# A change to a kernel

A Trainium2 kernel in raw Bass. Each change is traced through the code before it is run; then its result is given, and at the end why.

## The inputs

From the reference program:

~~~python
kernel_name = 'mk_seq_postln_d1_jaxref_r4_5e6651'
_drawn_inputs = setup_inputs
def setup_inputs(seed: int=0):
    np.random.seed(seed)
    _w = jnp.asarray
    def _L0_attn_setup():
        import math
        import jax, jax.numpy as jnp
        import numpy as np
        B, S, DIM, HEADS = (1, 512, 256, 16)
        HEAD_DIM = DIM // HEADS
        key = jax.random.key(seed)
        ks = jax.random.split(key, 6)
        scale = DIM ** (-0.5)
        x = jax.random.normal(ks[0], (B, S, DIM), jnp.float32)
        wq = jax.random.normal(ks[1], (DIM, DIM), jnp.float32) * scale
        wk = jax.random.normal(ks[2], (DIM, DIM), jnp.float32) * scale
        wv = jax.random.normal(ks[3], (DIM, DIM), jnp.float32) * scale
        wo = jax.random.normal(ks[4], (DIM, DIM), jnp.float32) * scale
        pope_bias = -jax.random.uniform(ks[5], (HEADS, HEAD_DIM), jnp.float32) * 3.0
        return {'x': x, 'wq': wq, 'wk': wk, 'wv': wv, 'wo': wo, 'pope_bias': pope_bias}
    _L0_attn_in = _L0_attn_setup()
    def _L0_ffn_setup():
        import math
        import jax, jax.numpy as jnp
        import numpy as np
        D_MODEL = 256
        D_HIDDEN = 1024
        N_EXPERTS = 8
        TOP_K = 2
        CAPACITY_FACTOR = 1.25
        key = jax.random.key(seed)
        ks = jax.random.split(key, 8)
        s = 0.02
        x = jax.random.normal(ks[0], (4, 512, D_MODEL), dtype=jnp.float32)
        router_w = jax.random.normal(ks[1], (D_MODEL, N_EXPERTS), dtype=jnp.float32) * s
        router_b = jnp.zeros((N_EXPERTS,), dtype=jnp.float32)
        w1 = jax.random.normal(ks[2], (N_EXPERTS, D_MODEL, D_HIDDEN), dtype=jnp.float32) * s
        b1 = jnp.zeros((N_EXPERTS, D_HIDDEN), dtype=jnp.float32)
        w2 = jax.random.normal(ks[3], (N_EXPERTS, D_HIDDEN, D_MODEL), dtype=jnp.float32) * s
        b2 = jnp.zeros((N_EXPERTS, D_MODEL), dtype=jnp.float32)
        return {'x': x, 'router_w': router_w, 'router_b': router_b, 'w1': w1, 'b1': b1, 'w2': w2, 'b2': b2}
    _L0_ffn_in = _L0_ffn_setup()
    _d = {'L0_attn_x': _L0_attn_in['x'], 'L0_attn_wq': _L0_attn_in['wq'], 'L0_attn_wk': _L0_attn_in['wk'], 'L0_attn_wv': _L0_attn_in['wv'], 'L0_attn_wo': _L0_attn_in['wo'], 'L0_attn_pope_bias': _L0_attn_in['pope_bias'], 'L0_ffn_router_w': _L0_ffn_in['router_w'], 'L0_ffn_router_b': _L0_ffn_in['router_b'], 'L0_ffn_w1': _L0_ffn_in['w1'], 'L0_ffn_b1': _L0_ffn_in['b1'], 'L0_ffn_w2': _L0_ffn_in['w2'], 'L0_ffn_b2': _L0_ffn_in['b2']}
    _x0 = _d['L0_attn_x']
    _d['L0_attn_x'] = jax.random.normal(jax.random.fold_in(jax.random.key(seed), 1), (4, 1024, 256), dtype=_x0.dtype)
    del _x0
    return _d
def setup_inputs(seed=0):
    import zlib
    import numpy as np
    out = dict(_drawn_inputs(seed))
    spreads = {'L0_ffn_router_b': (0.0, 0.473), 'L0_ffn_b1': (0.0, 0.8), 'L0_ffn_b2': (0.0, 0.4)}
    factors = {}
    for name, (base, spread) in spreads.items():
        noise = np.random.default_rng([zlib.crc32(name.encode()), seed]).standard_normal(out[name].shape)
        drawn = base * np.exp(spread * noise) if base else spread * noise
        out[name] = jnp.asarray(drawn.astype(out[name].dtype))
    for name, factor in factors.items():
        out[name] = (out[name] * factor).astype(out[name].dtype)
    return out
~~~

## The kernel

This version passes the check below. Parts that the changes do not touch are left out, as marked.

~~~python
from contextlib import ExitStack
import concourse.bass as bass
from concourse import mybir
F32 = mybir.dt.float32
F32R = mybir.dt.float32r
BF16 = mybir.dt.bfloat16
I32 = mybir.dt.int32
ALU = mybir.AluOpType
ACT = mybir.ActivationFunctionType
AX = mybir.AxisListType
P = 128
BATCH, SEQ, DIM, HEADS = 4, 1024, 256, 16
HD = DIM // HEADS
EXPERTS, HIDDEN = 8, 1024
# ... lines 15 to 19 left out
KC = DIM // P
TB = SEQ // P
GH = 4
GROUPS = HEADS // GH
HALF = SEQ // 2
# ... lines 25 to 31 left out
HK = HIDDEN // P
CH = CAP // 2
GATES = DIM
TOKEN = DIM + EXPERTS
WIDE = TOKEN + 1
OOB = 2 * SLOTS
def misc_schedule():
# ... lines 39 to 51 left out
    for b in range(BATCH - 1):
        s0 = STEPS * GROUPS * b
        for i in range(4):
            put(s0 + (22, 30, 38, 46)[i], ("qk", 2 * b + 2, i))
            put(s0 + (54, 62, 70, 78)[i], ("qk", 2 * b + 3, i))
        for i in range(TB):
            put(s0 + (33, 34, 35, 41, 42, 43, 49, 50)[i], ("v", b + 1, i))
        for c, s in ((2 * b + 2, s0 + 56), (2 * b + 3, s0 + 84)):
            put(s, ("norms", c))
# ... lines 61 to 82 left out
def build(nc, x_d, xT_d, wq_d, wk_d, wv_d, wo_d, bias_d, wr_d, br_d, w1_d, b1_d, w2_d, b2_d,
          trig_d, ident_d, tri_d, blocks_d, rev_d, base_d, blank_d, number_d, wop_d, woz_d, tile_d, out):
# ... lines 85 to 92 left out
    split_d = nc.dram_tensor("split_scratch", (2, BATCH, 2, HEADS, 2 * HD, SEQ), F32).ap()
    disp_d = nc.dram_tensor("dispatched", (SLOTS, WIDE), F32).ap()
    sum_d = nc.dram_tensor("sum_scratch", (TOKENS + CAP, DIM), F32).ap()
    with ExitStack() as both:
        sb2 = lambda name, shape, dt=F32: both.enter_context(nc.sbuf_tensor(name, shape, dt))
        ident = sb2("ident", [P, P])
        area_k = sb2("area_k", [P, KC * 2 * SEQ])
        area_q = sb2("area_q", [P, 2, 2, SEQ], F32R)
        area_s = sb2("area_s", [P, 2 * 2 * 2 * HALF], F32R)
        areas = (area_k, area_q, area_s)
        attention(nc, jobs, soft_at, number, first, last, x_d, xT_d, wq_d, wk_d, wv_d, wo_d, bias_d, wr_d,
                  br_d, trig_d, ident_d, tri_d, blocks_d, rev_d, base_d, blank_d, number_d, wop_d, woz_d, w1_d,
                  w2_d, split_d, disp_d, sum_d, ident, areas)
# ... lines 106 to 113 left out
def attention(nc, jobs, soft_at, number, first, last, x_d, xT_d, wq_d, wk_d, wv_d, wo_d, bias_d, wr_d, br_d,
              trig_d, ident_d, tri_d, blocks_d, rev_d, base_d, blank_d, number_d, wop_d, woz_d, w1_d, w2_d,
              split_d, disp_d, sum_d, ident, areas):
    with ExitStack() as ctx:
        sb = lambda name, shape, dt=F32: ctx.enter_context(nc.sbuf_tensor(name, shape, dt))
        sem = lambda name: ctx.enter_context(nc.semaphore(name))
        area_k, area_q, area_s = areas
        qtrig = sb("qtrig", [P, 2, SEQ])[:]
        ktrig = area_k[:].rearrange("p (k t n) -> p k t n", k=KC, t=2)
        raw1, raw2, w1s, w2s = weight_views(areas)
        wqk = sb("wqk", [P, 2, KC, DIM])
        wv = sb("wv", [P, KC, TOKEN])
# ... lines 126 to 128 left out
        wr = sb("wr", [P, KC, EXPERTS])
# ... lines 130 to 133 left out
        square = sb("square", [P, 4, HALF], BF16)
# ... lines 135 to 138 left out
        ang = sb("ang", [P, 6, KC])
        xT = sb("xT", [P, KC, SEQ])[:]
        raws = [sb(f"raw{i}", [P, HALF]) for i in range(2)]
        softs = [sb(f"soft{i}", [P, HALF]) for i in range(2)]
        embs = [sb(f"emb{i}", [P, 2, HALF]) for i in range(2)]
        split = [area_s[:, 4 * HALF * i:4 * HALF * (i + 1)].rearrange("p (s t n) -> p s t n", s=2, t=2)
# ... lines 145 to 148 left out
        stacks = [area_q[:], sb("stacks1", [P, 2, 2, SEQ], F32R)[:]]
        qst, kst = [[stack[:, qk] for stack in stacks] for qk in range(2)]
        row_ones = sb("row_ones", [P, P], F32R)
        row_maxs = [sb(f"row_max{i}", [P, SEQ], F32R) for i in range(2)]
        val = [sb(f"val{i}", [P, TB, HEADS, HD + 1]) for i in range(2)]
        NPB, NSB = 4, 3
        prob = [sb(f"prob{i}", [P, 2 * HALF]) for i in range(NPB)]
        oraw = sb("oraw", [P, HALF])
        oden = sb("oden", [P, HALF])
        tri_f, blocks_f = oraw[:, 0:P], oraw[:, P:2 * P]
        onorm = sb("onorm", [P, HALF])
        aTs = [sb(f"aT{i}", [P, KC, SEQ]) for i in range(2)]
# ... lines 161 to 168 left out
        before = sb("before", [P, EXPERTS], BF16)
        scatter_idx = sb("scatter_idx", [P, 2, TB], I32)
        gmax = sb("gmax", [P, 2 * GH * TB])
        gneg = sb("gneg", [P, GH * TB])
        grow = sb("grow", [GH * TB, P], F32R)
        spsum = [ctx.enter_context(nc.psum_tensor(f"spsum{i}", [P, 2, HALF], F32)) for i in range(NSB)]
        opsum = ctx.enter_context(nc.psum_tensor("opsum", [P, HALF], F32))
        misc = ctx.enter_context(nc.psum_tensor("misc", [P, HALF], F32))
        s_bias, s_krow = sem("s_bias"), sem("s_krow")
        s_wv = sem("s_wv")
# ... lines 179 to 185 stand in the diff
        s_blank, s_w0, s_whi = sem("s_blank"), sem("s_w0"), sem("s_whi")
        s_chain = sem("s_chain")
        s_actchain = sem("s_actchain")
        s_angle, s_sin = sem("s_angle"), sem("s_sin")
# ... lines 190 to 196 stand in the diff
        s_fill = [sem(f"s_fill{i}") for i in range(2)]
        s_score, s_exp, s_pv = sem("s_score"), sem("s_exp"), sem("s_pv")
        s_ofree, s_norm, s_aT, s_last = sem("s_ofree"), sem("s_onorm"), sem("s_aT"), sem("s_last_tile")
        s_scaled, s_cross = sem("s_scaled"), [sem(f"s_cross{n}") for n in range(2)]
# ... lines 201 to 204 left out
        GEN = 2 * GH * TB
# ... lines 206 to 209 left out
        banks = [misc, *(b[:, n, :] for b in spsum for n in range(2))]
        def bank(job):
            n = number[job]
            if n < early:
                kind, _, i = (*job, 0)[:3]
                if (kind, i) == ("v", TB - 1):
                    return opsum
                return banks[{"qk": i, "v": (4, 5, 6, 0, 1, 4, 5)[i % 7], "norms": 2, "count": 3}[kind]]
            return banks[(n - late) % len(banks)] if n >= late else misc
        def last_bank(t):
            n = t - TB // 2
            return spsum[(2, 0)[n // 2]][:, n % 2, :]
        def jobs_at(s):
# ... lines 223 to 228 stand in the diff
            return softplus_at(s - 1)
        def sums_at(s, part):
            if s in [NSTEP - n * TB + (1, 1, 2)[part] for n in (1, 2)]:
                return s // TB - 1
            s -= (2, 3, 5)[part]
# ... lines 234 to 244 left out
            return None
        def filled(eng, grp):
            if grp == NG - 1:
                for n in range(2):
# ... lines 249 to 261 stand in the diff
            eng.wait_ge(s_hi, u + 1)
            eng.wait_ge(s_split, u + 1)
            for part in range(2):
                eng.dma_start(split_d[qk, b, part, 8 * ct:8 * ct + 8, :, HALF * half:HALF * (half + 1)]
                              .rearrange("h (d t) n -> (h d) t n", t=2),
                              split[u % 2][:, part].bitcast(F32)
                              ).then_inc(s_store[i] if c else s_first[i], 16)
        def write_x1(eng, u, done):
            b, t0, t1 = UNITS[u]
            eng.wait_ge(s_x1, rows_ready[u + 1])
            eng.dma_start(sum_d[b * SEQ + P * t0:b * SEQ + P * t1].rearrange("(t p) d -> p t d", p=P),
                          ress[b % 2][:, t0:t1, 0:DIM]).then_inc(done, 16)
        @block.sync
        def _(sp):
            sp.dma_start(ang[:, 0, :], bias_d).then_inc(s_bias, 16)
# ... lines 277 to 284 stand in the diff
            sp.dma_start(tri_f[:], tri_d).then_inc(s_const, 16)
            sp.dma_start(blocks_f[:], blocks_d).then_inc(s_const, 16)
            sp.dma_start(ident[:], ident_d).then_inc(s_const, 16)
            sp.dma_start(woT[:, :, 0:DIM], wo_d).then_inc(s_const, 16)
            sp.dma_start(br[:], br_d.to_broadcast((P, EXPERTS))).then_inc(s_const, 16)
            sp.dma_start(blank[:], blank_d).then_inc(s_blank, 16)
            sp.dma_start(rev[:].rearrange("p t e -> p (t e)"), rev_d).then_inc(s_const, 16)
# ... lines 292 to 306 stand in the diff
                    stored(sp, grp // 2, i)
                if grp >= 2:
                    sp.wait_ge(s_score, 2 * STEPS * (grp - 1))
                for qk in range(2):
                    for part in range(2):
                        sp.dma_start(stacks[par][:, qk, part].bitcast(F32),
                                     split_d[qk, b, part, h0:h0 + GH].rearrange("h r n -> (h r) n")
                                     ).then_inc(s_fill[par], 16)
                add_maxima(grp)
            def fill_crossed():
                grp, par = NG - 1, (NG - 1) % 2
                b, h0 = grp // GROUPS, GH * (grp % GROUPS)
                for i in range(4):
                    stored(sp, grp // 2, i)
                sp.wait_ge(s_score, 2 * STEPS * (grp - 1))
                for n in range(2):
                    cols = slice(HALF * n, HALF * (n + 1))
                    for qk in range(2):
                        for part in range(2):
                            sp.dma_start(stacks[par][:, qk, part, cols].bitcast(F32),
                                         split_d[qk, b, part, h0:h0 + GH, :, cols].rearrange("h r n -> (h r) n")
                                         ).then_inc(s_cross[n], 16)
                add_maxima(grp)
            def add_maxima(grp):
                sp.wait_ge(s_flag, grp // 2 + 1)
                flag = sp.value_load(flags[0:1, grp // 2:grp // 2 + 1], min_val=0, max_val=P)
                with sp.If(flag > 0):
                    sp.wait_ge(g_free, (GEN + 2) * (grp + 1))
                    for j in range(GH):
                        sp.dma_start(row_maxs[grp % 2][ROWS * j:ROWS * j + 1].bitcast(F32),
                                     grow[TB * j:TB * (j + 1)].bitcast(F32)).then_inc(g_row, 16)
                with sp.Else():
                    sp.sem_inc(g_row, 16 * GH)
            def gather_heads(blk):
# ... lines 341 to 343 left out
                if b >= 2 and blk % (2 * GROUPS) == 0:
                    sp.wait_ge(s_full, number["tile", b - 2, TB - 1] + 1)
                for j in range(GH):
# ... lines 347 to 356 stand in the diff
                b = grp // GROUPS
                if grp == NG - 2:
                    fill_crossed()
# ... lines 360 to 366 left out
                if grp % GROUPS == 0 and b < BATCH - 1:
                    sp.wait_ge(s_full, number["qk", 2 * b + 1, 3] + 1)
# ... lines 369 to 374 left out
                if grp == NG - 1:
                    sp.wait_ge(s_hi, NG * 2)
# ... lines 377 to 384 left out
        def _(pool):
            pool.memset(row_ones[:].bitcast(F32), 1.0).then_inc(s_krow, 1)
            for i in range(2):
                pool.memset(val[i][:, :, :, HD:HD + 1], 1.0)
# ... lines 389 to 393 left out
            def clear_slots():
                pool.wait_ge(s_blank, 16)
                pool.dma_start(disp_d.rearrange("(t p) d -> p t d", p=P),
                               blank[:].unsqueeze(1).to_broadcast((P, SLOTS // P, WIDE))
                               ).then_inc(s_zero, 16)
                pool.dma_start(sum_d[TOKENS:].rearrange("(t p) d -> p t d", p=P),
                               blank[:, 0:DIM].unsqueeze(1).to_broadcast((P, ST, DIM))
                               ).then_inc(s_zero, 16)
            def split_rest(c, i):
                u = 4 * c + i
                raw = raws[u % 2]
                pool.wait_ge(s_raw, u + 1)
                pool.wait_ge(s_full, number["norms", c - 1] + 1)
                pool.tensor_tensor(square[:, i], raw[:], raw[:], ALU.mult).then_inc(s_square, 1)
                pool.wait_ge(s_hi, u + 1)
                pool.tensor_tensor(split[u % 2][:, 1], embs[u % 2][:], split[u % 2][:, 0].bitcast(F32),
                                   ALU.subtract).then_inc(s_split, 1)
                store(pool, c, i)
# ... lines 412 to 433 left out
                        scatter_rows(u, t, k)
            def normalise(blk):
                if blk:
# ... lines 437 to 442 stand in the diff
                if s == 12:
                    clear_slots()
                if (blk := sums_at(s, 2)) is not None:
# ... lines 446 to 458 left out
        def _(act):
# ... lines 460 to 462 left out
                ins.then_inc(s_actchain, 1)
                act.wait_ge(s_actchain, done[0])
            act.wait_ge(s_angle, 1)
# ... lines 466 to 476 stand in the diff
                chained(act.activation(soft[:], soft[:], ACT.Exp, scale=-1.0 if u < 4 else 1.0))
                act.activation(soft[:], soft[:], ACT.Ln, bias=1.0).then_inc(s_soft, 1)
            def first_square(u):
                act.wait_ge(s_raw, u + 1)
                act.activation(square[:, u], raw_of(u)[:], ACT.Square).then_inc(s_square, 1)
            def first_values(i):
                act.wait_ge(s_full, number["v", 0, i] + 1)
                act.wait_ge(s_clear, 1)
                src = bank(("v", 0, i))
                act.copy(xlog[:, 0, i], src[:, DIM:TOKEN])
# ... lines 487 to 510 stand in the diff
                chained(act.activation(lnt[:, 1, t0:t1], lnt[:, 0, t0:t1], ACT.Ln))
                act.activation(lnt[:, 2, t0:t1], lnt[:, 1, t0:t1], ACT.Exp, scale=-0.5).then_inc(s_rstd, 1)
            def weight_halves():
                act.wait_ge(s_w0, 32)
                for i in range(4):
                    stored(act, NG // 2 - 1, i)
                act.copy(w1s[:, 0], raw1).then_inc(s_whi, 1)
                act.wait_ge(s_score, 2 * (NSTEP - TB))
                act.copy(w2s[:, 0], raw2).then_inc(s_whi, 1)
# ... lines 520 to 524 left out
            for s in range(last + 1):
                if s < NSTEP:
                    for u in (2 * s, 2 * s + 1):
# ... lines 528 to 530 left out
                        act.activation(prob[u % NPB][:], spsum[u % NSB][:].rearrange("p a n -> p (a n)"),
                                       ACT.Exp, scale=HD ** -0.5).then_inc(s_exp, 1)
                for u in softplus_at(s):
                    softplus(u)
# ... lines 535 to 549 left out
        def _(pe):
            def begin(job):
                n, kind, i = number[job], job[0], job[-1]
                if n >= late:
                    pe.wait_ge(s_free, max(n - len(banks) + 1, late))
# ... lines 555 to 560 left out
                elif kind in ("norms", "count"):
                    pe.wait_ge(s_free, 3 if kind == "norms" else 4)
# ... lines 563 to 567 left out
            def run(job):
                kind, c, i = (*job, 0)[:3]
                misc = bank(job)
                begin(job)
                if kind == "qk":
                    ct, qk, half = c % KC, i % 2, i // 2
                    pe.wait_ge(s_wqk[qk], 16)
                    x_loaded(c // KC, half)
                    for k in range(KC):
                        ins = pe.matmul(misc[:], wqk[:, qk, k, P * ct:P * (ct + 1)],
                                        xT[:, k, HALF * half:HALF * (half + 1)],
                                        start=k == 0, stop=k == KC - 1)
                elif kind == "v":
                    pe.wait_ge(s_wv, 16)
                    pe.wait_ge(s_centred, 1)
                    x_loaded(c, i // (TB // 2))
                    for k in range(KC):
                        ins = pe.matmul(misc[:, 0:TOKEN], xT[:, k, P * i:P * (i + 1)], wv[:, k, :],
                                        start=k == 0, stop=k == KC - 1)
                elif kind == "norms":
# ... lines 588 to 595 left out
                elif kind == "fold":
                    pe.wait_ge(s_wop, 32)
                    for k in range(KC + 1):
                        for d in range(KC):
                            ins = pe.matmul(misc[:, EXPERTS * k:EXPERTS * (k + 1)], wop[:, d, P * k:P * (k + 1)],
                                            wv[:, d, DIM:], start=d == 0, stop=d == KC - 1)
                elif kind == "tile":
                    b = UNITS[c][0]
                    pe.wait_ge(s_aT, 16 * GH * (2 * GROUPS * (b + 1) if b < BATCH - 1 else 2 * NG - 2))
# ... lines 605 to 607 left out
                elif kind == "place":
# ... lines 609 to 612 left out
                    for t in range(t0, t1 - 1):
                        pe.matmul(pos[:, t - t0 + 1:, :], ones[:],
                                  mask[:, t:t + 1, :].to_broadcast((P, t1 - 1 - t, EXPERTS)),
                                  start=False, stop=False)
                    ins = pe.matmul(pos, ones[:],
                                    before[:].unsqueeze(1).to_broadcast((P, t1 - t0, EXPERTS)),
                                    start=False, stop=True)
                ins.then_inc(s_full, 1)
            def group(grp, shifted):
# ... lines 622 to 626 left out
                    for g in groups:
                        row_maxima(g, s0)
                else:
                    for g in groups:
# ... lines 631 to 637 stand in the diff
                        filled(pe, 0)
                    if s == NSTEP - 3 * TB and not shifted:
                        pe.wait_ge(s_cross[0], 64)
                    if s == NSTEP - 3 * TB + TB // 2 and not shifted:
# ... lines 642 to 661 left out
            def row_maxima(grp, s0):
# ... lines 663 to 666 left out
                for j in range(GH):
                    rows = slice(ROWS * j, ROWS * (j + 1))
                    for t in range(TB):
                        for half in range(2):
# ... lines 671 to 673 left out
                            for i, (a, b) in enumerate(TERMS):
                                ins = pe.matmul(misc[:], qst[par][rows, a, P * t:P * (t + 1)],
                                                kst[par][rows, b, HALF * half:HALF * (half + 1)],
# ... lines 677 to 679 left out
                pe.transpose(misc[0:GH * TB, 0:P], gneg[:], ident[:]).then_inc(g_full, 1)
                pe.wait_ge(g_row, 16 * GH * (grp + 1))
                pe.wait_ge(s_krow, 1)
            def scores(s, shifted):
                (grp, qh), kt = ORDER[s // TB], s % TB
                par = grp % 2
                cols = slice(HALF * qh, HALF * (qh + 1))
                for i, (a, b) in enumerate(TERMS):
                    for j in range(GH):
                        rows, u = slice(ROWS * j, ROWS * (j + 1)), 2 * s + j // 2
                        if i == 0 and j % 2 == 0 and u >= NSB:
                            pe.wait_ge(s_exp, u - NSB + 1)
                        ins = pe.matmul(spsum[u % NSB][:, j % 2, :], kst[par][rows, a, P * kt:P * (kt + 1)],
                                        qst[par][rows, b, cols], start=i == 0,
# ... lines 694 to 696 left out
                if shifted:
                    for j in range(GH):
                        u = 2 * s + j // 2
                        ins = pe.matmul(spsum[u % NSB][:, j % 2, :], row_ones[ROWS * j:ROWS * j + 1],
                                        row_maxs[par][ROWS * j:ROWS * j + 1, cols], start=False, stop=True)
                        if j % 2 == 1:
                            ins.then_inc(s_score, 1)
            def values(s):
                (grp, _), kt = ORDER[s // TB], s % TB
                b, h0 = grp // GROUPS, GH * (grp % GROUPS)
# ... lines 707 to 711 left out
                for j in range(GH):
                    ins = pe.matmul(opsum[32 * j:32 * j + HD + 1, :], val[b % 2][:, kt, h0 + j, :],
                                    prob[(2 * s + j // 2) % NPB][:, HALF * (j % 2):HALF * (j % 2 + 1)],
                                    start=kt == 0, stop=kt == TB - 1)
                ins.then_inc(s_pv, 1)
            def last_tokens(t):
                tok = slice(P * t, P * (t + 1))
                pe.wait_ge(s_aT, 16 * GH * (2 * NG - 4))
# ... lines 720 to 722 left out
            def last_heads(t):
                if t > TB // 2:
                    last_tokens(t)
                pe.wait_ge(s_aT, 16 * GH * (2 * NG - 1))
                tok = slice(P * t, P * (t + 1))
                pe.matmul(last_bank(t)[:, 0:TOKEN], aTs[1][0:P // 2, 1, tok], woT[0:P // 2, 1, :],
                          start=False, stop=False)
            def last_group(t):
                n = t - TB // 2
                pe.wait_ge(s_norm, 2 * NG + n // 2)
                pe.matmul(last_bank(t)[:, 0:TOKEN], onorm[:, P * n:P * (n + 1)], woz[:], start=False, stop=True
# ... lines 734 to 745 stand in the diff
                            filled(pe, s // STEPS)
                        choose(s // STEPS)
                    continue
                if s == NSTEP:
# ... lines 750 to 770 left out
        def _(dve):
            links = [0]
            def link(ins):
                links[0] += 1
                ins.then_inc(s_chain, 1)
                dve.wait_ge(s_chain, links[0])
            counts = {}
            def tell(ins, s):
                counts[s.name] = counts.get(s.name, 0) + 1
                ins.then_inc(s, 1)
                dve.wait_ge(s, counts[s.name])
            dve.wait_ge(s_bias, 16)
            link(dve.tensor_scalar(ang[:, 1, :], ang[:, 0, :], -2 * PI, 0.0, ALU.max, ALU.min))
# ... lines 784 to 792 stand in the diff
            link(dve.tensor_scalar(ang[:, 4, :], ang[:, 4, :], -1.0, None, ALU.mult))
            def key_angles(ct, cols):
                cosb, sinb, nsinb = ang[:, 4, ct:ct + 1], ang[:, 5, ct:ct + 1], ang[:, 3, ct:ct + 1]
                for t, first_factor in ((0, nsinb), (1, sinb)):
                    link(dve.tensor_scalar(ktrig[:, ct, t, cols], qtrig[:, 1 - t, cols], first_factor, None,
                                           ALU.mult))
                    link(dve.scalar_tensor_tensor(ktrig[:, ct, t, cols], qtrig[:, t, cols], cosb,
# ... lines 800 to 806 stand in the diff
            def first_product(u):
                qk, half = u % 2, u // 2
                table = ktrig[:, 0] if qk else qtrig
# ... lines 810 to 851 stand in the diff
                u = 4 * c + i
                raw, soft = raws[u % 2], softs[u % 2]
                dve.wait_ge(s_soft, u + 1)
                tell(dve.scalar_tensor_tensor(raw[:], raw[:], 0.0, soft[:], ALU.max, ALU.add), s_raw)
                encode(c, i)
            def encode(c, i):
                ct, qk, half = c % KC, i % 2, i // 2
                u = 4 * c + i
                raw = raw_of(u)
                table, emb = qtrig if qk == 0 else ktrig[:, ct], embs[u % 2]
                if u >= 2:
                    dve.wait_ge(s_split, u - 1)
                link(dve.tensor_tensor(emb[:], raw[:].unsqueeze(1).to_broadcast((P, 2, HALF)),
                                       table[:, :, HALF * half:HALF * (half + 1)], ALU.mult))
            def round_high(u):
                if u >= 2:
                    v = u - 2
                    stored(dve, v // 4, v % 4)
                tell(dve.tensor_copy(split[u % 2][:, 0], embs[u % 2][:]), s_hi)
            def read_out(job):
                kind, c, i = (*job, 0)[:3]
                misc = bank(job)
                dve.wait_ge(s_full, number[job] + 1)
                if kind == "qk":
                    u = 4 * c + i
                    raw, soft = raws[u % 2], softs[u % 2]
                    if u >= 2:
                        dve.wait_ge(s_square, u - 1)
                    tell(dve.tensor_copy(raw[:], misc[:]), s_free)
                    tell(dve.scalar_tensor_tensor(soft[:], raw[:], -1.0, raw[:], ALU.mult, ALU.min), s_abs)
                elif kind == "v":
                    link(dve.tensor_copy(xlog[:, c % 2, i], misc[:, DIM:TOKEN]))
                    tell(dve.tensor_copy(val[c % 2][:, i, :, 0:HD],
                                         misc[:, 0:DIM].rearrange("p (h d) -> p h d", h=HEADS)), s_free)
                elif kind == "norms":
                    tell(dve.tensor_reduce(tops[:], misc[:], AX.X, ALU.max), s_top)
                    tell(dve.memset(pairs[:], 0.0), s_free)
                elif kind == "count":
                    tell(dve.tensor_copy(pairs[:], misc[0:1, 0:P]), s_free)
                    top, row = pairs[:, 0:P // 2], pairs[:, P // 2:]
                    link(dve.tensor_tensor(top, top, row, ALU.max))
                    link(dve.tensor_tensor(row[:, 0:P // 4], top[:, 0:P // 4], top[:, P // 4:], ALU.mult))
                    link(dve.tensor_reduce(row[:, P // 4:P // 4 + 1], row[:, 0:P // 4], AX.X, ALU.max))
                    tell(dve.tensor_scalar(flags[0:1, c:c + 1], row[:, P // 4:P // 4 + 1],
                                           BOUND ** 2 * HD, None, ALU.is_gt), s_flag)
                elif kind == "fold":
                    link(dve.tensor_copy(woz[:, DIM:], misc[:, KC * EXPERTS:(KC + 1) * EXPERTS]))
                    tell(dve.tensor_copy(woT[:, :, DIM:], misc[:, 0:KC * EXPERTS].rearrange(
                        "p (k e) -> p k e", k=KC)), s_free)
                elif kind == "tile":
                    b, t0, t1 = UNITS[c]
                    res = ress[b % 2]
                    if i == t0:
                        dve.wait_ge(s_res, 16 * (b + 1))
                    link(dve.tensor_tensor(rt[:, 2, i], misc[:, DIM:TOKEN], xlog[:, b % 2, i], ALU.add))
                    tell(dve.tensor_tensor(res[:, i, 0:DIM], misc[:, 0:DIM], res[:, i, 0:DIM], ALU.add), s_free)
                    link(dve.bn_stats(stats[:, i, :], res[:, i, 0:DIM]))
                    link(dve.bn_aggr(mv[:, i, :], stats[:, i, :]))
                    if i + 1 == t1:
                        tell(dve.tensor_scalar(lnt[:, 0, t0:t1], mv[:, t0:t1, 1], EPS, None, ALU.add), s_var)
                elif kind == "place":
                    _, t0, t1 = UNITS[c]
                    slots(c, misc[:, 0:(t1 - t0) * EXPERTS].rearrange("p (t e) -> p t e", e=EXPERTS))
            def wide(a, n):
                return a.unsqueeze(2).to_broadcast((P, n, EXPERTS))
            def logits(t0, t1):
                T, n = slice(t0, t1), t1 - t0
                link(dve.tensor_tensor(rt[:, 0, T], rt[:, 2, T], wide(lnt[:, 4, T], n), ALU.mult))
                link(dve.tensor_tensor(rt[:, 0, T], rt[:, 0, T],
                                       br[:].unsqueeze(1).to_broadcast((P, n, EXPERTS)), ALU.add))
                link(dve.tensor_reduce(rs[:, 0, T], rt[:, 0, T], AX.X, ALU.max))
                tell(dve.tensor_tensor(rt[:, 1, T], rt[:, 0, T], wide(rs[:, 0, T], n), ALU.subtract),
                     s_logit)
            def last_outputs():
# ... lines 926 to 928 left out
                link(dve.stream_shuffle(oden[:], opsum[:], [HD] * 32))
                dve.wait_ge(s_aT, 16 * GH * blk)
                for half in range(2):
                    cols = slice(HALF // 2 * half, HALF // 2 * (half + 1))
                    link(dve.reciprocal(oden[:, cols], oden[:, cols]))
                    tell(dve.tensor_tensor(onorm[:, cols], opsum[:, cols], oden[:, cols], ALU.mult), s_norm)
            def last_unit():
                u = len(UNITS) - 1
                b, t0, t1 = UNITS[u]
                T = slice(t0, t1)
                link(dve.tensor_copy(ress[b % 2][:, T, TOKEN], token_no[:, TB * b + t0:TB * b + t1]))
                for t in range(t0, t1):
# ... lines 941 to 943 left out
                    link(dve.tensor_tensor(rt[:, 2, t], last_bank(t)[:, DIM:TOKEN], xlog[:, b % 2, t], ALU.add))
                tell(dve.tensor_scalar(lnt[:, 0, T], mv[:, T, 1], EPS, None, ALU.add), s_var)
                dve.wait_ge(s_rstd, u + 1)
                newton(dve, link, lnt[:, :, T])
                tell(dve.scalar_tensor_tensor(rs[:, 7, T], mv[:, T, 0], -1.0, lnt[:, 4, T], ALU.mult, ALU.mult),
# ... lines 949 to 958 left out
            def norm_pair(u, i):
                t0, res = UNITS[u][1] + 2 * i, ress[UNITS[u][0] % 2]
                for t in (t0, t0 + 1):
                    ins = dve.tensor_scalar(res[:, t, 0:DIM], res[:, t, 0:DIM], mv[:, t, 0:1],
                                            lnt[:, 4, t:t + 1], ALU.subtract, ALU.mult)
                    if t == t0:
                        link(ins)
                tell(ins, s_x1)
            def top_two(u):
                b, t0, t1 = UNITS[u]
                T, n = slice(t0, t1), t1 - t0
                below = rt[:, 1, T]
                for k in range(2):
                    pick = rt[:, 4 + k, T]
                    if k == 0:
                        link(dve.scalar_tensor_tensor(rt[:, 7, T], below, 0.0, rev[:, T], ALU.is_equal, ALU.mult))
                    else:
                        link(dve.tensor_reduce(rs[:, 4, T], rt[:, 3, T], AX.X, ALU.max))
                        link(dve.tensor_tensor(rt[:, 7, T], rt[:, 3, T], wide(rs[:, 4, T], n), ALU.is_equal))
                        link(dve.tensor_tensor(rt[:, 7, T], rt[:, 7, T], rev[:, T], ALU.mult))
# ... lines 979 to 1016 left out
            def general_maxima(grp):
                dve.wait_ge(s_flag, grp // 2 + 1)
                flag = dve.value_load(flags[0:1, grp // 2:grp // 2 + 1], min_val=0, max_val=P)
                with dve.If(flag > 0):
# ... lines 1021 to 1028 left out
                    dve.tensor_copy(grow[:], misc[0:GH * TB, 0:P]).then_inc(g_free, 1)
# ... lines 1030 to 1075 left out
def experts(nc, w1_d, b1_d, w2_d, b2_d, tile_d, disp_d, sum_d, ident, areas, out):
    with ExitStack() as ctx:
        sb = lambda name, shape, dt=F32: ctx.enter_context(nc.sbuf_tensor(name, shape, dt))
        sem = lambda name: ctx.enter_context(nc.semaphore(name))
# ... lines 1080 to 1169 left out
        def _(pool):
            for e in range(EXPERTS):
# ... lines 1172 to 1174 left out
                for t in range(ST):
                    pool.wait_ge(s_eo, ST * e + t + 1)
                    pool.indirect_dma_start(
                        sum_d, bass.IndirectOffsetOnAxis(ap=add_idx[e % 2][:, t:t + 1], axis=0),
                        eo[e % 2][:, t, :], None, bounds_check=TOKENS + CAP - 1,
                        compute_op=ALU.add).then_inc(s_add, 16)
# ... lines 1181 to 1238 left out
        def _(act):
            def first_half(e):
# ... lines 1241 to 1243 left out
                act.copy(w1s[e % 2][:, 0], raw1).then_inc(s_w1hi, 1)
            def second_half(e):
# ... lines 1246 to 1248 left out
                act.copy(w2s[e % 2][:, 0], raw2).then_inc(s_w2hi, 1)
# ... lines 1250 to 1290 left out
        def _(dve):
            links = [0]
            def link(ins):
                links[0] += 1
                ins.then_inc(s_chain, 1)
                dve.wait_ge(s_chain, links[0])
            def turned(e, t):
# ... lines 1298 to 1305 left out
                dve.tensor_tensor(lo, src, hi.bitcast(F32), ALU.subtract).then_inc(s_turned, 1)
            def remainder(e, t):
                k = t % KC
                if t < KC:
                    dve.wait_ge(s_w1hi, e)
                    dve.tensor_tensor(w1s[e % 2][:, 1, k], raw1[:, k], w1s[e % 2][:, 0, k].bitcast(F32),
                                      ALU.subtract).then_inc(s_w1lo, 1)
                elif t < 2 * KC:
                    part = slice(HK // KC * k, HK // KC * (k + 1))
# ... lines 1315 to 1318 left out
            def index(e):
# ... lines 1320 to 1331 left out
                dve.tensor_tensor(add_idx[e % 2][:], extra[:], token, ALU.add).then_inc(s_index, 1)
# ... lines 1333 to 1335 left out
            for e in range(EXPERTS):
                for m in range(HK):
# ... lines 1338 to 1343 left out
                    dve.tensor_tensor(hids[:, 1, m], hraw[n % NH][:], hids[:, 0, m].bitcast(F32),
                                      ALU.subtract).then_inc(s_hid, 1)
# ... lines 1346 to 1372 left out
            def scale_and_shift(n):
# ... lines 1374 to 1376 left out
                dve.scalar_tensor_tensor(lnt[b][:, 5, t0:t1], mv[:, b, t0:t1, 0], -1.0,
                                         lnt[b][:, 4, t0:t1], ALU.mult, ALU.mult).then_inc(s_shift, 1)
# ... lines 1379 to 1433 left out
~~~

## The check

Each version is built for the chip and then run in the instruction-level simulator with its race detector on. The run must end, and the outputs must be finite and agree with the reference within bounds. A version can fail by a data race, a semaphore race, a deadlock, NaN or inf, wrong values, a read of memory that it has not written, or a refusal by the build. The simulator fills memory that was never written with NaN and refuses most reads of bytes that still belong to an earlier tile.

## Change 1, to the kernel above

~~~diff
--- before.py
+++ after.py
@@ -179,7 +179,7 @@
         s_wqk, s_trig, s_xfirst = [[sem(f"{n}{i}") for i in range(2)] for n in ("s_wqk", "s_trig", "s_xfirst")]
         s_vcopy = sem("s_vcopy")
         s_setup, s_clear, s_sums = sem("s_setup"), sem("s_clear"), sem("s_sums")
-        s_emb, s_late = sem("s_emb"), sem("s_late_angles")
+        s_emb = sem("s_emb")
         s_wr, s_mean, s_centred = sem("s_wr"), sem("s_mean"), sem("s_centred")
         s_raw, s_hi = sem("s_raw"), sem("s_hi")
         s_const, s_wop, s_xT, s_res, s_zero = sem("s_const"), sem("s_wop"), sem("s_xT"), sem("s_res"), sem("s_zero")
@@ -190,7 +190,7 @@
         s_full, s_free = sem("s_misc_full"), sem("s_misc_free")
         s_abs, s_soft = sem("s_abs"), sem("s_soft")
         s_split = sem("s_split")
-        s_half = sem("s_half")
+        s_direct = [sem(f"s_direct{i}") for i in range(4)]
         s_first = [sem(f"s_first{i}") for i in range(4)]
         s_store = [sem(f"s_store{i}") for i in range(4)]
         s_square, s_top, s_flag = sem("s_square"), sem("s_top"), sem("s_flag")
@@ -223,6 +223,8 @@
             return jobs.get(s, ())
         def raw_of(u):
             return (oden, onorm)[u - 2] if u in (2, 3) else raws[u % 2]
+        def soft_of(u):
+            return prob[u - 2][:, 0:HALF] if u in (2, 3) else softs[u % 2]
         def softplus_at(s):
             return [u for u in sorted(soft_at) if soft_at[u] == s]
         def splits_at(s):
@@ -249,13 +251,16 @@
                     eng.wait_ge(s_cross[n], 64)
                 return
             if grp == 0:
-                eng.wait_ge(s_half, 64)
-            eng.wait_ge(s_fill[grp % 2], 64 * (grp // 2 + 1))
+                for i in range(4):
+                    eng.wait_ge(s_direct[i], 64)
+                return
+            eng.wait_ge(s_fill[grp % 2], 64 * ((grp + 1) // 2))
         def stored(eng, c, i):
             if c:
                 eng.wait_ge(s_store[i], 32 * c)
             else:
                 eng.wait_ge(s_first[i], 32)
+                eng.wait_ge(s_direct[i], 64)
         def store(eng, c, i):
             b, ct, qk, half = c // KC, c % KC, i % 2, i // 2
             u = 4 * c + i
@@ -277,8 +282,8 @@
             sp.dma_start(wqk[:, 0], wq_d).then_inc(s_wqk[0], 16)
             sp.dma_start(xT[:, :, 0:HALF], xT_d[0][:, :, 0:HALF]).then_inc(s_xfirst[0], 16)
             sp.dma_start(wqk[:, 1], wk_d).then_inc(s_wqk[1], 16)
+            sp.dma_start(qtrig[:, :, 0:HALF], trig_d[:, :, 0:HALF]).then_inc(s_trig[0], 16)
             sp.dma_start(wr[:], wr_d).then_inc(s_wr, 16)
-            sp.dma_start(qtrig[:, :, 0:HALF], trig_d[:, :, 0:HALF]).then_inc(s_trig[0], 16)
             sp.dma_start(xT[:, :, HALF:], xT_d[0][:, :, HALF:]).then_inc(s_xfirst[1], 16)
             sp.dma_start(qtrig[:, :, HALF:], trig_d[:, :, HALF:]).then_inc(s_trig[1], 16)
             sp.dma_start(wv[:, :, 0:DIM], wv_d).then_inc(s_wv, 16)
@@ -292,15 +297,13 @@
             sp.dma_start(token_no[:], number_d).then_inc(s_const, 16)
             sp.dma_start(slot_base[:].rearrange("p t e -> p (t e)"), base_d).then_inc(s_const, 16)
             sp.dma_start(ress[0][:, :, 0:DIM], x_d[0]).then_inc(s_res, 16)
-            def fill_half(n):
-                for i in (2 * n, 2 * n + 1):
-                    stored(sp, 0, i)
-                cols = slice(HALF * n, HALF * (n + 1))
-                for qk in range(2):
-                    for part in range(2):
-                        sp.dma_start(stacks[0][:, qk, part, cols].bitcast(F32),
-                                     split_d[qk, 0, part, 0:GH, :, cols].rearrange("h r n -> (h r) n")
-                                     ).then_inc(s_fill[0] if n else s_half, 16)
+            def fill_direct(i):
+                qk, cols = i % 2, slice(HALF * (i // 2), HALF * (i // 2 + 1))
+                for part, ready in ((0, s_hi), (1, s_split)):
+                    sp.wait_ge(ready, i + 1)
+                    for t in range(2):
+                        sp.dma_start(stacks[0][t:P:2, qk, part, cols].bitcast(F32),
+                                     split[i % 2][0:GH * HD, part, t].bitcast(F32)).then_inc(s_direct[i], 16)
             def fill(grp):
                 b, h0, par = grp // GROUPS, GH * (grp % GROUPS), grp % 2
                 for i in range(4):
@@ -347,10 +350,8 @@
                     r = (g % 2) * GH * HD + HD * j
                     sp.dma_start(aTs[b % 2][r:r + HD, g // 2, HALF * qh:HALF * (qh + 1)],
                                  onorm[32 * j:32 * j + HD, :]).then_inc(s_aT, 16)
-            for n in range(2):
-                store(sp, 0, 2 * n)
-                store(sp, 0, 2 * n + 1)
-                fill_half(n)
+            for i in range(4):
+                fill_direct(i)
             add_maxima(0)
             fill(1)
             for grp in range(NG):
@@ -437,6 +438,8 @@
                     pool.wait_ge(s_aT, 16 * GH * blk)
                 pool.wait_ge(s_sums, 2 * blk + 2)
                 pool.tensor_tensor(onorm[:], oraw[:], oden[:], ALU.mult).then_inc(s_norm, 1)
+            for i in range(4):
+                store(pool, 0, i)
             for s in range(last + 1):
                 for u in splits_at(s):
                     split_rest(u // 4, u % 4)
@@ -466,11 +469,9 @@
             act.activation(ang[:, 3:5, :], ang[:, 1:3, :], ACT.Sin).then_inc(s_sin, 1)
             act.preload_act_table_set("natural_log_exp_and_others")
             def softplus(u):
-                soft = softs[u % 2]
+                soft = soft_of(u)
                 if u < 4:
                     act.wait_ge(s_full, number["qk", 0, u] + 1)
-                    if u >= 2:
-                        act.wait_ge(s_raw, u - 1)
                     chained(act.activation(soft[:], bank(("qk", 0, u))[:], ACT.Abs))
                 else:
                     act.wait_ge(s_abs, u - 3)
@@ -487,24 +488,18 @@
                 act.copy(val[0][:, i, :, 0:HD], src[:, 0:DIM].rearrange("p (h d) -> p h d", h=HEADS)
                          ).then_inc(s_vcopy, 1)
             def first_batch():
-                softplus(0)
-                softplus(1)
-                first_square(0)
-                softplus(2)
-                first_square(1)
-                softplus(3)
-                first_values(0)
-                first_values(1)
-                first_square(2)
-                first_square(3)
-                act.wait_ge(s_trig[1], 16)
-                for t in range(2):
-                    act.mul(ktrig[:, 0, t, HALF:], qtrig[:, 1 - t, HALF:], ang[:, (3, 5)[t], 0:1]).then_inc(s_late, 1)
+                for u in range(4):
+                    softplus(u)
                 act.wait_ge(s_emb, 1)
+                act.copy(split[0][:, 0], embs[0][:]).then_inc(s_hi, 1)
+                for u in range(4):
+                    first_square(u)
+                for i in range(TB):
+                    first_values(i)
+                act.wait_ge(s_emb, 2)
                 stored(act, 0, 0)
+                act.wait_ge(s_hi, 2)
                 act.copy(split[0][:, 0], embs[0][:]).then_inc(s_hi, 1)
-                for i in range(2, TB):
-                    first_values(i)
             def rstd_guess(u):
                 _, t0, t1 = UNITS[u]
                 act.wait_ge(s_var, u + 1)
@@ -631,7 +626,8 @@
                         pe.sem_inc(g_full, GEN + 1)
                 if grp == 0 and not shifted:
                     idle_products(pe, banks[3][:, 0:P], ident, 5)
-                    pe.wait_ge(s_half, 64)
+                    pe.wait_ge(s_direct[0], 64)
+                    pe.wait_ge(s_direct[1], 64)
                     pe.wait_ge(s_vcopy, TB)
                 for s in range(s0, s0 + STEPS * len(groups)):
                     if s == TB // 2 and not shifted:
@@ -734,12 +730,15 @@
                           ).then_inc(s_last, 1)
             pe.wait_ge(s_krow, 1)
             idle_products(pe, spsum[2][:, 1, 0:P], row_ones[:].bitcast(F32), 13)
-            pe.wait_ge(s_wr, 16)
-            for k in range(KC):
-                ins = pe.matmul(opsum[:, 0:EXPERTS], row_ones[:].bitcast(F32), wr[:, k, :],
-                                start=k == 0, stop=k == KC - 1)
-            ins.then_inc(s_mean, 1)
+            def column_means():
+                pe.wait_ge(s_wr, 16)
+                for k in range(KC):
+                    ins = pe.matmul(banks[6][:, 0:EXPERTS], row_ones[:].bitcast(F32), wr[:, k, :],
+                                    start=k == 0, stop=k == KC - 1)
+                ins.then_inc(s_mean, 1)
             for s in range(first, last + 1):
+                if s == -6:
+                    column_means()
                 if 0 <= s < NSTEP:
                     if s % STEPS == 0 and s < NSTEP - STEPS:
                         if s:
@@ -784,9 +783,6 @@
             link(dve.tensor_scalar(ang[:, 1, :], ang[:, 1, :], PI, None, ALU.add))
             link(dve.scalar_tensor_tensor(ang[:, 2, :], ang[:, 1, :], -1.0, ang[:, 1, :], ALU.mult, ALU.min))
             tell(dve.tensor_scalar(ang[:, 2, :], ang[:, 2, :], PI / 2, None, ALU.add), s_angle)
-            dve.wait_ge(s_mean, 1)
-            tell(dve.scalar_tensor_tensor(wv[:, :, DIM:], opsum[:, 0:EXPERTS].unsqueeze(1).to_broadcast(
-                (P, KC, EXPERTS)), -1.0 / DIM, wr[:], ALU.mult, ALU.add), s_centred)
             link(dve.memset(opsum[:], 0.0))
             dve.wait_ge(s_sin, 1)
             link(dve.tensor_scalar(ang[:, 5, :], ang[:, 3, :], -1.0, None, ALU.mult))
@@ -800,7 +796,7 @@
                                                   ktrig[:, ct, t, cols], ALU.mult, ALU.add))
             def first_raw(u):
                 dve.wait_ge(s_soft, u + 1)
-                tell(dve.scalar_tensor_tensor(raw_of(u)[:], bank(("qk", 0, u))[:], 0.0, softs[u % 2][:],
+                tell(dve.scalar_tensor_tensor(raw_of(u)[:], bank(("qk", 0, u))[:], 0.0, soft_of(u)[:],
                                               ALU.max, ALU.add), s_raw)
                 dve.sem_inc(s_free, 1)
                 counts[s_free.name] = counts.get(s_free.name, 0) + 1
@@ -810,42 +806,41 @@
                 tell(dve.tensor_tensor(embs[u % 2][:], raw_of(u)[:].unsqueeze(1).to_broadcast((P, 2, HALF)),
                                        table[:, :, HALF * half:HALF * (half + 1)], ALU.mult), s_emb)
             def first_rest(u):
-                if u == 2:
-                    dve.wait_ge(s_hi, 3)
-                    counts[s_hi.name] = 3
+                if u in (0, 2):
+                    dve.wait_ge(s_hi, u + 1)
+                    counts[s_hi.name] = u + 1
                 else:
-                    stored(dve, 0, 1)
+                    if u == 3:
+                        stored(dve, 0, 1)
                     tell(dve.tensor_copy(split[u % 2][:, 0], embs[u % 2][:]), s_hi)
                 tell(dve.tensor_tensor(split[u % 2][:, 1], embs[u % 2][:], split[u % 2][:, 0].bitcast(F32),
                                        ALU.subtract), s_split)
-            def late_angles(t):
-                dve.wait_ge(s_late, t + 1)
-                link(dve.scalar_tensor_tensor(ktrig[:, 0, t, HALF:], qtrig[:, t, HALF:], ang[:, 4, 0:1],
-                                              ktrig[:, 0, t, HALF:], ALU.mult, ALU.add))
-            def first_split(u):
-                encode(0, u)
-                round_high(u)
-                tell(dve.tensor_tensor(split[u % 2][:, 1], embs[u % 2][:], split[u % 2][:, 0].bitcast(F32),
-                                       ALU.subtract), s_split)
+            def centre():
+                dve.wait_ge(s_mean, 1)
+                tell(dve.scalar_tensor_tensor(wv[:, :, DIM:], banks[6][:, 0:EXPERTS].unsqueeze(1).to_broadcast(
+                    (P, KC, EXPERTS)), -1.0 / DIM, wr[:], ALU.mult, ALU.add), s_centred)
             def first_batch():
                 dve.wait_ge(s_trig[0], 16)
                 key_angles(0, slice(0, HALF))
-                for u in (0, 1):
-                    first_raw(u)
-                    first_split(u)
-                for u in (2, 3):
-                    first_raw(u)
+                first_raw(0)
+                first_product(0)
+                centre()
+                first_raw(1)
+                first_product(1)
+                first_raw(2)
+                first_raw(3)
+                first_rest(0)
+                first_rest(1)
+                read_out(("norms", 0))
                 dve.wait_ge(s_trig[1], 16)
                 first_product(2)
-                read_out(("norms", 0))
-                late_angles(0)
                 read_out(("count", 0))
-                first_rest(2)
-                late_angles(1)
+                key_angles(0, slice(HALF, SEQ))
                 dve.wait_ge(s_vcopy, TB)
                 dve.sem_inc(s_free, TB)
                 counts[s_free.name] += TB
                 first_product(3)
+                first_rest(2)
                 first_rest(3)
                 dve.wait_ge(s_setup, 1)
             def split_unit(c, i):
~~~

### Trace

1. Hunks in order.
- `s_late` is dropped, and `s_half` is replaced by four `s_direct[i]`.
- `soft_of(u)` puts units 2 and 3 in `prob[0]` and `prob[1]`, columns 0:512.
- `filled` and `stored` get new thresholds.
- The `wr` and first `qtrig` loads swap places on SP.
- `fill_half` becomes `fill_direct`, SBUF `split` to SBUF `stacks[0]`.
- SP's start loop runs `fill_direct(i)`, and the stores of unit set 0 move to Pool.
- ACT `softplus` loses its `s_raw` wait for u >= 2, and ACT `first_batch` is reordered with new `s_emb` and `s_hi` waits.
- PE waits on `s_direct[0]` and `s_direct[1]`. The router mean moves to `banks[6]`, issued at s == -6.
- DVE moves the centring to `centre()`, drops `late_angles` and `first_split`, and makes units 0 and 1 use `first_product` and `first_rest`.

2. Does `fill_direct` put rows in the right places? The DRAM route maps split partition (h d) and index t to row 2d+t of head h, so the stack row is 32h+2d+t = 2(16h+d)+t. The new copy sends partition p in 0:64 to row `t:P:2`, which is 2p+t. There are 64 rows on both sides and 512 columns of four bytes. The partition step sits in dim 0, where the DMA queues take the partition. Each i has 2 parts x 2 t = 4 DMAs x 16 = 64, matching every `s_direct[i]` wait. Closed.

3. `filled` counts. Group 0 no longer adds to `s_fill[0]`. Group 1 waits 64*(2//2)=64 on `s_fill[1]`. Group 2 waits 64*(3//2)=64 on `s_fill[0]`, its first fill. Group 3 waits 128 and group 4 waits 128, each the second fill of its parity. These agree with `fill`'s four DMAs.

4. PE starts group 0 after `s_direct[0]` and `s_direct[1]`: query and key columns 0:512. Key tiles 0 to 3 with the first query half need only those. At TB//2 = 4, `filled(pe, 0)` waits for all four. Closed.

5. Is `prob[0]` as softplus storage safe? ACT writes it in `softplus(2)`, and `first_raw(2)` reads it after `s_soft` reaches 3. The first Exp into it needs `s_score`, hence `s_direct[1]`, hence `s_hi` = 2 from `first_rest(1)`, which DVE issues after `first_raw(2)` and `first_raw(3)` have been waited for by `tell`. The dropped `s_raw` wait protected `softs[0]` and `softs[1]`, which units 2 and 3 no longer touch. Closed.

6. `banks[6]` is `spsum[2][:, 1]`. PE writes the means there after its own idle products. DVE reads after `s_mean`. The next printed user is v job 2, which waits `s_centred` >= 1, after DVE's read. The `opsum` memset is linked before `centre()`, so v job 7 into `opsum` follows it too. Whether any v job stands before s == -6 depends on the omitted schedule lines; it is not guessed at.

7. `s_hi` counts. ACT posts 1 for unit 0. DVE `first_rest(0)` waits 1, then `first_rest(1)` posts 2. ACT waits 2 before posting its second copy, giving 3. DVE `first_rest(2)` waits 3 and sets the count to 3, then `first_rest(3)` posts 4. Increments by the two engines are ordered. `s_split` goes 1, 2, 3, 4 on DVE alone.

8. `s_emb` counts. `first_product(u)` ends in `tell(..., s_emb)` for every u, and `tell` posts one. The new DVE order is `first_product(0)` giving 1, `first_product(1)` giving 2, `first_product(2)` giving 3 and `first_product(3)` giving 4. In the earlier version only units 2 and 3 used it, so ACT's wait of 1 meant unit 2. ACT now has:
`act.wait_ge(s_emb, 1)` then `act.copy(split[0][:, 0], embs[0][:])`, which is unit 0, correct;
`act.wait_ge(s_emb, 2)`, `stored(act, 0, 0)`, `act.wait_ge(s_hi, 2)`, then the same copy, meant for unit 2.
The value 2 is met by unit 1's product into `embs[1]`. Does it cover unit 2's write of `embs[0]`? Not by itself.

9. Can another wait supply that order? `stored(act, 0, 0)` needs `s_first[0]` >= 32 and `s_direct[0]` >= 64; both come from DMAs of unit 0, gated by `s_hi` 1 and `s_split` 1. `s_hi` >= 2 comes from `first_rest(1)`. On DVE, `first_rest(1)` is followed by `read_out(("norms", 0))`, `dve.wait_ge(s_trig[1], 16)` and only then `first_product(2)`. All those conditions are therefore posted before unit 2's product.

10. Can `first_values(i)` supply it? They wait `s_full` for v jobs and `s_clear`. The v jobs wait `s_wv`, `s_centred` and the x halves. Banks 0 and 1 are freed by `first_raw`, the reuse of 4 and 5 by ACT's own copies, and 6 and `opsum` by the DVE work ahead of `s_centred` (step 6), as far as printed. If the norms and count jobs precede them on PE, count needs `tops`, read out before `first_product(2)`, and the printed wait is `s_free` 4, reached at `first_raw(3)`. The only `s_free` post after the product is count's readout, which none of these banks needs. Part of `begin` is left out, so an accidental wait there stays possible. ACT also lost its `s_trig[1]` wait, and that would not cover the product anyway.

11. Consequence: the DVE write of `embs[0]` in `first_product(2)` and the ACT read of `embs[0]` are unordered. If ACT runs first, `split[0][:, 0]` gets unit 0's high part again; DVE's remainder for unit 2 then compensates only to F32R precision. The reverse hazard, unit 0's copy against unit 2's write, is closed by `first_rest(0)` waiting `s_hi` 1.

12. Remaining places. The `split[0]` rewrite for unit 2 waits for both store and direct copies through `stored`. DVE's `split[1]` rewrite waits `stored(dve, 0, 1)`. Pool's stores of units 0 to 3 wait `s_hi` and `s_split`, which need only units' own progress and earlier stores, so no cycle: unit 2 needs store 0, unit 3 needs store 1. `key_angles` for the second half runs on DVE before `first_product(3)` reads it, with links.

13. The weight falls on step 8: a threshold of 2 where the third product is the one read, with no other printed order. The forecast is a data race on `embs[0]` between ACT's copy and DVE's product; wrong values would be a later and less certain symptom.

Verdict before the run: it fails with a data race (chance of passing: 7 in 100).

### Result

The version failed with a data race.

~~~text
RaceCondition: Single-core race (core 0)
READ(emb0) without proper synchronization with prior op WRITE(emb0) which is DVE instruction #24, but this READ is only synchronized with DVE instructions through #20.
Prior Instruction I-19634 : DVE TensorTensor wait:S[s_trig1]>=16 out=[dt.float32@emb0_set:[[1024, 128], [1, 1024]]] in=[dt.float32@oden_set:[[512, 128], [0, 2], [1, 512]], dt.float32@qtrig_set+512:[[2048, 128], [1024, 2], [1, 512]]] op=AluOpType.mult  update:S[s_emb]++1
Current Instruction I-1450 : ACT TensorCopy wait:S[s_hi]>=2 out=[dt.float32r@area_s_set:[[4096, 128], [1, 1024]]] in=[dt.float32@emb0_set:[[1024, 128], [1, 1024]]]  update:S[s_hi]++1
~~~

## Trying a fix

Step 8 found this fault. The message's READ(emb0) is ACT's second copy from `embs[0]`; the prior WRITE(emb0), DVE #24, is `first_product(2)`, reading `oden`. ACT's waits reach only DVE #20. Unit 2's product is the third `s_emb` post, so the threshold must be 3.

~~~diff
--- before.py
+++ after.py
@@ -497,5 +497,5 @@
                 for i in range(TB):
                     first_values(i)
-                act.wait_ge(s_emb, 2)
+                act.wait_ge(s_emb, 3)
                 stored(act, 0, 0)
                 act.wait_ge(s_hi, 2)
~~~

Count 3 is posted by `first_product(2)`, so ACT's copy follows the write it reads. No printed cycle arises: before that product DVE needs unit 0's and 1's `s_hi` posts, the squares behind the norms and `s_trig[1]`, all independent of the second copy. `first_product(3)` comes later and uses `embs[1]`. The remaining risk is a later fault, in the moved stores, fills or omitted schedule, that this race hid. Chance of passing: 85 in 100.

The patched version passed the check.

The run confirms that the threshold 3 lets the whole check pass and closes no cycle; it is not a chip run. The patch cures the fault and adds only the order that the copy needs, since the product it now waits for is its input. It gives up no part of the change. ACT's other printed wait on `s_emb`, for 1, rightly means unit 0 and needs no mending.

## Why change 1 failed

The reader's waits must count an increment that is ordered after the write being read; a smaller count, met by another unit's earlier post, does not by itself give that order, and no other wait gave it here. The rule comes from the message and the code. Before the change only units 2 and 3 posted `s_emb`, so the first post protected this copy.

On a chip ACT could copy unit 0's data again (not run): the Trainium skill's architecture page says engines run in parallel and synchronise only through semaphores.

The trace in hindsight. The forecast was right, and step 8 decided it.

Step 9 is false in "All those conditions are therefore posted before unit 2's product": `s_first[0]` and `s_direct[0]` are DMA completions that may arrive on either side of it. They merely do not depend on it.

Step 10 is false in "The only `s_free` post after the product is count's readout": `dve.sem_inc(s_free, TB)` also follows, fed by ACT's own `s_vcopy`. Its doubt about the unseen part of `begin` is settled by "only synchronized with DVE instructions through #20".

Step 12 is too narrow in "which need only units' own progress and earlier stores": unit 2's `s_hi` on ACT follows all eight `first_values`, and its `s_split` on DVE follows `dve.wait_ge(s_vcopy, TB)`. The patched version keeps both orders and passes, so they close no cycle.

Step 11's precision claim rests on left-out `TERMS`. Step 6 left the schedule open; the patched version passes with that same placement of the means.

To carry over. When a change adds posts to a semaphore or reorders them, recount every wait on it and check which write each threshold really covers; with alternating buffers, check which unit's.
